# A change to a kernel

A Trainium2 kernel in raw Bass. Each change is traced through the code before it is run; then its result is given, and at the end why.

## The inputs

From the reference program:

~~~python
kernel_name = 'mk_decoder_postln_d2_seqx_r4_1a5188'
~~~

The reference program's inputs, by name, type and shape:

~~~text
x: float32 [8, 256, 256]
ctx_1024: float32 [8, 256, 256]
fside_BxSxS2_0: float32 [8, 256, 256]
mask_Bx1xSxS2_ik1: int32 [8, 1, 256, 256]
mask_Bx1xSxS2_bk0: bool [8, 1, 256, 256]
L0_attn_Wz: float32 [4, 256, 64]
L0_attn_bz: float32 [4, 64]
L0_attn_Wh: float32 [4, 256, 64]
L0_attn_bh: float32 [4, 64]
L0_attn_Wg: float32 [256, 256]
L0_attn_bg: float32 [256]
L0_xattn_Wq: float32 [256, 256]
L0_xattn_bq: float32 [256]
L0_xattn_Wk: float32 [256, 256]
L0_xattn_bk: float32 [256]
L0_xattn_Wv: float32 [256, 256]
L0_xattn_bv: float32 [256]
L0_xattn_Wo: float32 [256, 256]
L0_xattn_bo: float32 [256]
L0_ffn_weight: float32 [256, 256]
L0_ffn_gamma: float32 [256]
L0_ffn_beta: float32 [256]
L1_attn_Wq: float32 [256, 256]
L1_attn_bq: float32 [256]
L1_attn_Wk: float32 [256, 256]
L1_attn_bk: float32 [256]
L1_attn_Wv: float32 [256, 256]
L1_attn_bv: float32 [256]
L1_attn_Wo: float32 [256, 256]
L1_attn_bo: float32 [256]
L1_attn_rel_k: float32 [41, 16]
L1_attn_rel_v: float32 [41, 16]
L1_xattn_Wk: float32 [256, 256]
L1_xattn_bk: float32 [256]
L1_xattn_Wq: float32 [256, 256]
L1_xattn_bq: float32 [256]
L1_xattn_Wv: float32 [256, 256]
L1_xattn_bv: float32 [256]
L1_xattn_Wo: float32 [256, 256]
L1_xattn_bo: float32 [256]
L1_ffn_w_gate: int32 [768, 256]
L1_ffn_w_up: int32 [768, 256]
L1_ffn_w_down: int32 [256, 768]
~~~

## The kernel

This version passes the check below. Parts that the changes do not touch are left out, as marked.

~~~python
from contextlib import ExitStack
import concourse.bass as bass
import numpy as np
from concourse import mybir
F32 = mybir.dt.float32
BF16 = mybir.dt.bfloat16
I32 = mybir.dt.int32
U8 = mybir.dt.uint8
ALU = mybir.AluOpType
ACT = mybir.ActivationFunctionType
AX = mybir.AxisListType
RMAX = bass.bass_isa.ReduceOp.max
RADD = bass.bass_isa.ReduceOp.add
P = 128
B, S, D = 8, 256, 256
H, DH = 16, 16
HID = 768
FT = D // P
TT = S // P
# ... lines 20 to 31 left out
NB = 2 * REL
GRP = 3
NG = (H + GRP - 1) // GRP
COLS = ["bz0", "bz1", "bh0", "bh1", "bg0", "bg1", "x0_bq0", "x0_bq1", "x0_bk0", "x0_bk1",
        "sa_bq0", "sa_bq1", "sa_bk0", "sa_bk1", "x1_bq0", "x1_bq1", "x1_bk0", "x1_bk1",
        "rel_first", "rel_last", "rel_v_last",
        "x0_bv0", "x0_bv1", "sa_bv0", "sa_bv1", "x1_bv0", "x1_bv1"] + [f"head{i}" for i in range(8)]
ROWS = ["x0_bo", "sa_bo", "x1_bo"]
WMATS = ["Wz", "Wh", "Wg", "x0_Wq", "x0_Wk", "x0_Wv", "x0_Wo", "ffn", "sa_Wq", "sa_Wk", "sa_Wv",
         "sa_Wo", "x1_Wq", "x1_Wk", "x1_Wv", "x1_Wo"]
def ge(eng, sem, value):
    if isinstance(value, int) and value <= 0:
        return
    eng.wait_ge(sem, value)
def hold(eng, sem, value):
    if isinstance(value, int) and value <= 0:
# ... lines 48 to 50 left out
class Steps:
    def __init__(self, eng, sem, batch, per):
        self.eng, self.sem, self.start, self.per, self.n = eng, sem, batch * per, per, 0
    def __call__(self, ins):
        self.n += 1
        ins.then_inc(self.sem, 1)
    def wait(self):
        self.eng.wait_ge(self.sem, self.start + self.n)
    def hold(self):
        hold(self.eng, self.sem, self.start + self.n)
    def end(self):
        assert self.n == self.per, (self.n, self.per)
def rolled(eng, body):
    body(0, True, False)
    body(1, True, True)
    with eng.Fori(2, B) as b:
        body(b, True, True)
    body(B, False, True)
def decoder_kernel(nc, xT, ctxT, fside, mask0, mask1, wmats, cols_d, rows_d, gb, gate_up, down,
                   ident_d, rel_win, rel_v_blocks, out, stages=6):
    ctx = ExitStack()
    with ctx:
        def sb(name, shape, dt=F32):
            return ctx.enter_context(nc.sbuf_tensor(name, shape, dt))
        def sem(name):
            return nc.alloc_semaphore(name)
        bank = [ctx.enter_context(nc.psum_tensor(f"bank{i}", [P, 512], F32)) for i in range(8)]
        x_feat = sb("x_feat", [P, FT, B * S])
# ... lines 79 to 81 left out
        W = {n: w_all_mats[:, i, :, :] for i, n in enumerate(WMATS)}
# ... lines 83 to 90 left out
        kA = sb("kA", [P, FT, S])
# ... lines 92 to 102 left out
        y_sb = sb("y_sb", [P, TT, D])
        st = sb("st", [P, TT, 6])
        mv = sb("mv", [P, TT, 2])
        ve = sb("ve", [P, TT])
        rstd = sb("rstd", [P, TT])
        xn = sb("xn", [P, TT, D])
# ... lines 109 to 112 left out
            i = ROWS.index(name)
            return rows[:, i * D:(i + 1) * D]
        loaded_x0 = sem("loaded_x_first")
        loaded_x = sem("loaded_x_rest")
        loaded_gru = sem("loaded_gru_weights")
        loaded_c = sem("loaded_c")
        loaded_w = sem("loaded_w")
        loaded_small = sem("loaded_small")
        const_made = sem("const_made")
        N_SMALL = 5 + 1
        skew = nc.dram_tensor("skew_scratch", (B, TT, H, P, EW), F32, kind="Internal").ap()
        band = nc.dram_tensor("band_scratch", (B, TT, H, P, WIN), F32, kind="Internal").ap()
# ... lines 125 to 143 stand in the diff
                last = dve.bn_aggr(mv[:, t, :], st[:, t, :])
            step(last)
# ... lines 146 to 161 stand in the diff
        def transpose_tiles(pe, dst, src, done):
            dv = dst[:, :].rearrange("p (f t) -> p f t", f=FT)
            for i in range(TT):
                for j in range(FT):
                    last = pe.transpose(dv[:, j, i * P:(i + 1) * P], src[:, i, j * P:(j + 1) * P],
                                        ident[:, :])
            last.then_inc(done, 1)
        def project_cols(pe, dst, w, rhs, done):
            for m in range(FT):
                for k in range(FT):
                    last = pe.matmul(dst[:, m * S:(m + 1) * S], w[:, k, m * P:(m + 1) * P],
                                     rhs[:, k, :], start=(k == 0), stop=(k == FT - 1))
            last.then_inc(done, 1)
        def project_rows(pe, dst, src, w, bias, done):
            for t in range(TT):
                for k in range(FT):
                    last = pe.matmul(dst[:, t * D:(t + 1) * D], src[:, k, t * P:(t + 1) * P],
                                     w[:, k, :], start=(k == 0), stop=(k == FT - 1 and bias is None))
                if bias is not None:
                    last = pe.matmul(dst[:, t * D:(t + 1) * D], ones[:, :], bias, start=False,
# ... lines 182 to 207 left out
        bias = sb("bias", [P, TT, S])
# ... lines 209 to 216 left out
        with nc.Block(no_gpsimd_drain=True) as block:
            @block.sync
            def _(sp):
                sp.dma_start(x_feat[:, :, 0:S], xT[:, 0:S].rearrange("(k p) n -> p k n", p=P))\
                    .then_inc(loaded_x0, 16)
                for i, n in enumerate(WMATS[:3]):
                    sp.dma_start(W[n][:, :, :], wmats[i].rearrange("(k p) n -> p k n", p=P))\
                        .then_inc(loaded_gru, 16)
                for k in range(FT):
                    sp.dma_start(x_feat[:, k, S:], xT[k * P:(k + 1) * P, S:]).then_inc(loaded_x, 16)
                for i, n in enumerate(WMATS[3:]):
                    sp.dma_start(W[n][:, :, :], wmats[i + 3].rearrange("(k p) n -> p k n", p=P))\
# ... lines 229 to 244 left out
                dve.memset(vv[:, :, :, DH:DH + 1], 1.0).then_inc(const_made, 1)
                dve.memset(dist[:, 0, :, 0:ZPAD], 0.0).then_inc(zeros_made, 1)
        gz_mm, gh_mm, gg_mm, gy_mm, gx_mm = (sem(f"gru_{n}_mm") for n in "zhgyx")
        g_tanh, g_gate, g_h, g_y = sem("gru_tanh"), sem("gru_gate"), sem("gru_h"), sem("gru_yT")
        g_steps, g_stat, g_rstd, g_xn = (sem(f"gru_{n}") for n in ("steps", "stat", "rstd", "xn"))
        g_half, g_evac, g_kept = sem("gru_half"), sem("gru_evac"), sem("gru_kept")
        g_zsteps = sem("gru_zsteps")
        hbias = sb("hbias", [P, 4])
        th, za, zz = q_full, kA, kB
        hb, hh, tg, yT = Sx[:, 0, :, :], Sx[:, 1, :, :], Pr[:, 0, :, 0:S], Pr[:, 1, :, 0:S]
        with nc.Block(no_gpsimd_drain=True) as block:
            @block.tensor
            def _(pe):
# ... lines 258 to 267 stand in the diff
                        ge(pe, g_gate, t)
                        project_cols(pe, bank[2], W["Wg"], hh, gg_mm)
# ... lines 270 to 275 stand in the diff
                        ge(pe, g_xn, t)
                        transpose_tiles(pe, bank[3], yT, gy_mm)
# ... lines 278 to 300 stand in the diff
                        ge(act, g_y, t)
                        for m in range(FT):
# ... lines 303 to 313 stand in the diff
                dve.tensor_scalar(hbias[:, 0:2], cols[:, 0:2], 0.5, None, ALU.mult)
                dve.tensor_scalar(hbias[:, 2:4], cols[:, 4:6], 0.5, None, ALU.mult).then_inc(g_half, 1)
                dve.wait_ge(loaded_x0, 16)
                def body(b, head, tail):
# ... lines 318 to 323 stand in the diff
                        dve.wait_ge(gh_mm, b + 1)
                        for m in range(FT):
                            last = dve.scalar_tensor_tensor(
                                out=hb[:, m, :], in0=bank[1][:, m * S:(m + 1) * S],
                                scalar=cols[:, 2 + m:3 + m], in1=zz[:, m, :], op0=ALU.add,
                                op1=ALU.mult)
                        step(last)
                    if tail:
                        t = b - 1
                        step = Steps(dve, g_steps, t, 1)
                        dve.wait_ge(g_gate, t + 1)
                        ge(dve, gy_mm, t)
                        step(dve.scalar_tensor_tensor(out=yT, in0=tg, scalar=1.0, in1=hh,
                                                      op0=ALU.add, op1=ALU.mult))
                        step.wait()
                        dve.scalar_tensor_tensor(out=yT, in0=yT, scalar=0.5, in1=batch(x_feat, t),
                                                 op0=ALU.mult, op1=ALU.add).then_inc(g_y, 1)
                        step.end()
                    if head:
                        zstep.wait()
                        ge(dve, gg_mm, b)
                        for m in range(FT):
                            last = dve.tensor_tensor_scan(hh[:, m, :], za[:, m, :], hb[:, m, :], 0.0,
                                                          ALU.mult, ALU.add)
                        last.then_inc(g_h, 1)
                        zstep.end()
# ... lines 350 to 356 stand in the diff
                with dve.Fori(2, B) as b:
                    body(b, True, True)
                body(B, False, True)
                dve.wait_ge(g_kept, B)
            @block.gpsimd
# ... lines 362 to 368 stand in the diff
                for b in range(B):
                    for t in range(TT):
                        sp.dma_start(skew[b, t, :, :, 0:ZPAD].rearrange("h p e -> p h e"),
                                     dist[:, 0, :, 0:ZPAD]).then_inc(skew_zeroed, 16)
                hold(sp, skew_zeroed, 16 * B * TT)
                hold(sp, loaded_w, 16 * (len(WMATS) - 3))
                hold(sp, loaded_c, 16 * FT)
                hold(sp, rel_in, 16 * 2)
        def ffn():
            s_ = lambda n: sem(f"ffn_{n}")
            stat, rstd_ready, xq_ready, part_max, all_max, w_sum, w_all, scaled = (
                s_(n) for n in ("stat", "rstd", "xq", "part_max", "all_max", "w_sum", "w_all", "scaled"))
# ... lines 381 to 397 left out
            W_ = W["ffn"]
            with nc.Block(no_gpsimd_drain=True) as block:
# ... lines 400 to 404 left out
                def _(dve):
                    step = Steps(dve, w_steps, 0, 8)
                    step(dve.tensor_scalar(wneg, W_[:, :, :], -1.0, None, ALU.mult))
                    step.wait()
                    step(dve.tensor_tensor(absw, W_[:, :, :], wneg, ALU.max))
                    step.wait()
# ... lines 411 to 414 left out
                    step.wait()
                    step(dve.tensor_scalar(wmask, absw, sc[:, 0:1], None, ALU.is_gt))
                    step.wait()
                    step(dve.tensor_tensor(absw, absw, wmask, ALU.mult))
                    step.wait()
# ... lines 420 to 424 left out
                    step.wait()
# ... lines 426 to 428 left out
                    step.wait()
                    step(dve.reciprocal(sc[:, 2:3], sc[:, 1:2]))
                    step.wait()
                    step.end()
                    step = Steps(dve, a_steps, 0, 4)
                    step(dve.tensor_scalar(sc[:, 3:4], wall[:, 1:2], sc[:, 2:3], None, ALU.mult))
                    dve.wait_ge(gb_in, 16)
                    with dve.Fori(0, B) as b:
                        st_ = Steps(dve, stat, b, 3)
                        for t in range(TT):
                            last = dve.bn_stats(st[:, t, :], x_tok[:, b, t, :])
                        st_(last)
                        st_.hold()
                        for t in range(TT):
                            last = dve.bn_aggr(mv[:, t, :], st[:, t, :])
                        st_(last)
                        st_.wait()
                        st_(dve.tensor_scalar(ve[:, :], mv[:, :, 1], EPS, None, ALU.add))
                        r_ = Steps(dve, r_steps, b, 3)
                        for t in range(TT):
                            last = dve.scalar_tensor_tensor(out=y_sb[:, t, :], in0=x_tok[:, b, t, :],
                                                            scalar=mv[:, t, 0:1], in1=norm_gb[:, 0, :],
                                                            op0=ALU.subtract, op1=ALU.mult)
                        r_(last)
                        r_.wait()
                        dve.wait_ge(rstd_ready, b + 1)
                        for t in range(TT):
                            last = dve.scalar_tensor_tensor(out=x_aff[:, b, t, :], in0=y_sb[:, t, :],
                                                            scalar=rstd[:, t:t + 1], in1=norm_gb[:, 1, :],
                                                            op0=ALU.mult, op1=ALU.add)
                        r_(last)
                        r_.wait()
# ... lines 461 to 466 left out
                    step.wait()
                    step(dve.reciprocal(sc[:, 5:6], sc[:, 4:5]))
                    step(dve.tensor_scalar(sc[:, 3:4], sc[:, 3:4], sc[:, 4:5], None, ALU.mult))
                    step.wait()
                    step.end()
                @block.gpsimd
                def _(pool):
# ... lines 474 to 477 left out
                    with pool.Fori(0, B) as b:
                        pool.wait_ge(stat, 3 * b + 3)
                        pool.tensor_tensor(rstd[:, :], ve[:, :], neghalf[:, :], ALU.pow)\
                            .then_inc(rstd_ready, 1)
                    pool.wait_ge(part_max, 1)
                    pool.partition_all_reduce(pmax[:, 1:2], pmax[:, 0:1], P, RMAX).then_inc(all_max, 1)
            qt_mm, y_mm, xt_mm, q_sb, xt_sb, q_steps, n_steps, rstd2, xn_ready, kept = (
                s_(n) for n in ("qt_mm", "y_mm", "xt_mm", "q_sb", "xt_sb", "q_steps", "n_steps", "rstd2",
                                "xn", "kept"))
            qt = bank[0][:, 0:TT * D // 2].bitcast(BF16).rearrange("p (f t) -> p f t", f=FT)
            qu, qv = Sx[:, 0, :, :], Sx[:, 1, :, :]
            with nc.Block(no_gpsimd_drain=True) as block:
                @block.vector
                def _(dve):
                    def body(b, head, tail):
                        if head:
                            step = Steps(dve, q_steps, b, 3)
                            step(dve.tensor_scalar(qu, x_aff[:, b, :, :], sc[:, 5:6], QMAX, ALU.mult, ALU.min))
                            step.wait()
                            step(dve.tensor_scalar(qv, qu, -QMAX, MAGIC, ALU.max, ALU.add))
                            step.wait()
                            ge(dve, qt_mm, b)
                            step(dve.tensor_scalar(q_tok[:, 0, :, :], qv, MAGIC, None, ALU.subtract))
                            step.end()
                        if tail:
                            t = b - 1
                            norm_begin(dve, n_steps, t, y_mm, t + 1, bank[1], True, sc[:, 3:4])
                            norm_end(dve, rstd2, t, xn_ready, [(xt_mm, t), (kept, t)])
                    rolled(dve, body)
                    dve.wait_ge(kept, B)
                @block.gpsimd
                def _(pool):
                    with pool.Fori(0, B) as b:
                        keep_batch(pool, b, n_steps, rstd2, xn_ready, kept)
                @block.scalar
                def _(act):
                    def body(b, head, tail):
                        if head:
                            act.wait_ge(qt_mm, b + 1)
                            ge(act, y_mm, b)
                            act.activation(q_feat[:, 0, :, :], qt, ACT.Copy).then_inc(q_sb, 1)
                        if tail:
                            t = b - 1
                            hold(act, xt_mm, t + 1)
                            act.activation(batch(x_feat, t),
                                           bank[2][:, :].rearrange("p (f t) -> p f t", f=FT), ACT.Copy)\
                                .then_inc(xt_sb, 1)
                    rolled(act, body)
                @block.tensor
                def _(pe):
                    def body(b, head, tail):
                        if head:
                            pe.wait_ge(q_steps, 3 * b + 3)
                            ge(pe, q_sb, b)
                            for i in range(TT):
                                for j in range(FT):
                                    last = pe.transpose(qt[:, j, i * P:(i + 1) * P],
                                                        q_tok[:, 0, i, j * P:(j + 1) * P], ident_bf[:, :])
                            last.then_inc(qt_mm, 1)
                            pe.wait_ge(q_sb, b + 1)
                            ge(pe, xn_ready, b)
                            project_rows(pe, bank[1], q_feat[:, 0, :, :], tern, None, y_mm)
                        if tail:
                            t = b - 1
                            pe.wait_ge(xn_ready, t + 1)
                            ge(pe, xt_sb, t)
                            transpose_tiles(pe, bank[2], xn, xt_mm)
                    rolled(pe, body)
        def swiglu():
            s_ = lambda n: sem(f"glu_{n}")
            g_mm, u_mm, th_sb, prod, h_sb, y_mm, n_steps, rstd2, xn_ready, stored, w_dq, g_steps = (
                s_(n) for n in ("gate_mm", "up_mm", "tanh", "product", "hidden", "y_mm", "n_steps", "rstd2",
                                "xn", "stored", "w_dequant", "g_steps"))
# ... lines 551 to 555 left out
            g_banks, u_banks = bank[0:PAIRS], bank[5:5 + PAIRS]
            with nc.Block(no_gpsimd_drain=True) as block:
                @block.tensor
                def _(pe):
                    pe.wait_ge(w_dq, 3)
                    def body(b, head, tail):
                        if head:
                            for j in range(PAIRS):
                                for w_, banks, done, free in ((wg, g_banks, g_mm, prod),
                                                              (wu, u_banks, u_mm, h_sb)):
                                    ge(pe, free, PAIRS * (b - 1) + j + 1)
                                    dst = banks[j]
                                    for i in range(2):
                                        for k in range(FT):
                                            m = 2 * j + i
                                            last = pe.matmul(dst[:, i * S:(i + 1) * S],
                                                             w_[:, k, m * P:(m + 1) * P],
                                                             x_feat[:, k, bass.ds(b * S, S)],
                                                             start=(k == 0), stop=(k == FT - 1))
                                    last.then_inc(done, 1)
                                if j == 0 and tail:
                                    down_product(b - 1)
                        elif tail:
                            down_product(b - 1)
                    def down_product(t):
                        pe.wait_ge(h_sb, PAIRS * (t + 1))
                        ge(pe, n_steps, 4 * t - 3)
                        for tt in range(TT):
                            for k in range(HT):
                                last = pe.matmul(bank[4][:, tt * D:(tt + 1) * D],
# ... lines 586 to 588 left out
                    rolled(pe, body)
                @block.scalar
                def _(act):
                    def body(b):
                        for j in range(PAIRS):
                            n = PAIRS * b + j
                            act.wait_ge(g_mm, n + 1)
                            ge(act, prod, n if j == 0 else n - 1)
                            act.activation(tanh[j % 2], g_banks[j][:, :].rearrange("p (i t) -> p i t", i=2),
                                           ACT.Tanh, scale=0.5).then_inc(th_sb, 1)
                    body(0)
                    with act.Fori(1, B) as b:
                        body(b)
                @block.vector
                def _(dve):
                    def norm(t):
                        norm_begin(dve, n_steps, t, y_mm, t + 1, bank[4], True)
                        norm_end(dve, rstd2, t, xn_ready, [(stored, 16 * t)])
                    for w_ in (wg, wu, wd):
                        dve.tensor_scalar(w_, w_.bitcast(I32), 1.0 / 127.0, None, ALU.mult).then_inc(w_dq, 1)
                    def body(b, head, tail):
                        if head:
                            for j in range(PAIRS):
                                n = PAIRS * b + j
                                dve.wait_ge(th_sb, n + 1)
                                ge(dve, h_sb, n if j == 0 else n - 1)
                                dve.scalar_tensor_tensor(
                                    out=gt[j % 2], in0=tanh[j % 2], scalar=1.0,
                                    in1=g_banks[j][:, :].rearrange("p (i t) -> p i t", i=2),
                                    op0=ALU.add, op1=ALU.mult).then_inc(prod, 1)
                                dve.wait_ge(prod, n + 1)
                                dve.wait_ge(u_mm, n + 1)
                                if j == 0:
                                    ge(dve, y_mm, b)
                                dve.scalar_tensor_tensor(
                                    out=hid[:, 2 * j:2 * j + 2, :], in0=gt[j % 2], scalar=0.5,
                                    in1=u_banks[j][:, :].rearrange("p (i t) -> p i t", i=2),
                                    op0=ALU.mult, op1=ALU.mult).then_inc(h_sb, 1)
                                if j == 0 and tail:
                                    norm(b - 1)
                        elif tail:
                            norm(b - 1)
                    rolled(dve, body)
                @block.gpsimd
                def _(pool):
                    with pool.Fori(0, B) as b:
                        pool.wait_ge(n_steps, 4 * b + 4)
                        pool.tensor_tensor(rstd[:, :], ve[:, :], neghalf[:, :], ALU.pow)\
                            .then_inc(rstd2, 1)
                @block.sync
                def _(sp):
                    with sp.Fori(0, B) as b:
                        hold(sp, xn_ready, b + 1)
                        sp.dma_start(out[b].rearrange("(t p) f -> p t f", p=P), xn[:, :, :])\
                            .then_inc(stored, 16)
                    hold(sp, stored, 16 * B)
        def relative_logits():
# ... lines 646 to 650 left out
            HP = H // FT
            def copies(eng, b, mine):
                for m in range(FT):
                    eng.wait_ge(r_mm, TT * (FT * b + m) + mine + 1)
                    ge(eng, r_out[m][mine], 16 * b)
                    src = bank[TT * m + mine][:, 0:HP * NB].rearrange("p (h w) -> p h w", h=HP)
                    for lo, hi, s in ((0, NB, src),
                                      (NB, RW, src[:, :, NB - 1:NB].broadcast_to([P, HP, RW - NB]))):
# ... lines 659 to 661 left out
            with nc.Block(no_gpsimd_drain=True) as block:
                @block.vector
                def _(dve):
                    qc = cols[:, COLS.index("sa_bq0"):COLS.index("sa_bq0") + 2]
                    dve.tensor_tensor(dv[:, :], dv2[:, 0, :], dv2[:, 1, :], ALU.subtract)
                    for i in range(HP):
                        dve.tensor_scalar(rel_blocks[:, i * NB:(i + 1) * NB], rel_rows[:, :],
                                          col("rel_first"), col(f"head{i}"), ALU.subtract, ALU.mult)
                    last = dve.tensor_scalar(qb[:, 0:2], qc, INV_SCALE, None, ALU.mult)
                    last.then_inc(prep, 1)
                    def body(b):
                        copies(dve, b, 0)
                    body(0)
                    with dve.Fori(1, B) as b:
                        body(b)
                @block.scalar
                def _(act):
                    act.wait_ge(prep, 1)
                    def body(b):
                        act.wait_ge(q_mm, b + 1)
                        ge(act, r_mm, FT * TT * b)
                        for m in range(FT):
                            last = act.activation(q_full[:, m, :], bank[7][:, m * S:(m + 1) * S],
                                                  ACT.Identity, bias=qb[:, m:m + 1], scale=INV_SCALE)
                        last.then_inc(q_sb, 1)
                        copies(act, b, 1)
                    body(0)
                    with act.Fori(1, B) as b:
                        body(b)
                @block.tensor
                def _(pe):
                    pe.wait_ge(prep, 1)
                    def body(b):
                        project_cols(pe, bank[7], W["sa_Wq"], batch(x_feat, b), q_mm)
                        pe.wait_ge(q_sb, b + 1)
                        for m in range(FT):
                            for t in range(TT):
                                ge(pe, r_sb[t], FT * (b - 1) + m + 1)
                                pe.matmul(bank[TT * m + t][:, 0:HP * NB], q_full[:, m, t * P:(t + 1) * P],
                                          rel_blocks[:, :], start=True, stop=True).then_inc(r_mm, 1)
                    body(0)
                    with pe.Fori(1, B) as b:
                        body(b)
                @block.sync
                def _(sp):
                    with sp.Fori(0, B) as b:
# ... lines 708 to 717 left out
        def attention(name, kind):
            rel = kind == "relative"
            kv = x_feat if rel else c_feat
            wq, wk, wv, wo = (W[f"{name}_W{c}"] for c in "qkvo")
# ... lines 722 to 730 left out
            n_steps, stat, rstd_ready, xn_ready, kept = (
                s_(n) for n in ("norm_steps", "stat", "rstd", "xn", "kept"))
# ... lines 733 to 741 left out
            mis = {n: bank[6 + i % 2] for i, n in enumerate(("q", "k", "v", "at", "y", "xt"))}
            if rel:
                T = dict(back=1, normed=2, ct01=3, ct01_sb=4, ct2=4, ct2_sb=5, w2=5, w2_sb=6, at=7, at_sb=8,
                         y=8, stat=9, xn=10, xt=11, xt_sb=12, q=10, k=12)
            else:
                T = dict(back=1, normed=2, at=3, at_sb=4, y=5, stat=6, xn=8, xt=9, xt_sb=10, q=7, k=11)
            OT_LOW = 10
            HP = H // FT
            def stepped(eng, first, body):
# ... lines 751 to 753 left out
                with eng.Fori(2, B - 1) as b:
# ... lines 755 to 757 left out
            with nc.Block(no_gpsimd_drain=True) as block:
                @block.tensor
                def _(pe):
                    pe.wait_ge(prep, 1)
                    def scores(b, h):
# ... lines 763 to 768 left out
                        dst = bank[h % 2]
# ... lines 770 to 775 left out
                    def turn(b, h):
                        pe.wait_ge(p_exp, H * b + h + 1)
                        ge(pe, pt_sb[h % 2], H // 2 * b + h // 2)
                        dst = bank[2 + h % 2]
# ... lines 780 to 784 left out
                    def weigh(b, h):
# ... lines 786 to 790 left out
                        if h == 8 and isinstance(b, int) and b == 0:
                            pe.wait_ge(bias_sb, 1)
                        g, c = h % 4, h // 4 % 2
                        for k in range(TT):
                            last = pe.matmul(bank[4 + h // 8][VW * g:VW * (g + 1), c * S:(c + 1) * S],
# ... lines 796 to 798 left out
                    def turn_back(t, cur):
# ... lines 800 to 802 left out
                        for tt in range(TT):
                            for j in range(H // 4):
                                o = j % 2 * S + tt * P
                                last = pe.transpose(bank[6 + tt][:, j * P:(j + 1) * P],
                                                    OT[:, j // 2, o:o + P], ident[:, :])
                        last.then_inc(back_mm, 1)
                    def turn_bands(t, r):
# ... lines 810 to 815 left out
                        for i in range(4):
# ... lines 817 to 819 left out
                            last = pe.transpose(bank[7 - r % 2][0:n, i * P:(i + 1) * P],
                                                bnd[:, tt, o:o + n], ident[:, :])
                        last.then_inc(ct_mm, 1)
                    def rel_values(t):
                        pe.wait_ge(ct_sb, 3 * t + 3)
                        for tt in range(TT):
                            for g in range(NG):
                                heads = min(GRP, H - GRP * g)
                                n, o = heads * NB, (tt * H + g * GRP) * DH
                                last = pe.matmul(bank[6][:, o:o + heads * DH], bT[0:n, tt * NG + g, :],
                                                 dv[0:n, 0:heads * DH], start=True, stop=True)
                        last.then_inc(w2_mm, 1)
                    def tail_steps(t, cur):
# ... lines 833 to 838 left out
                        def turn_x():
                            pe.wait_ge(xn_ready, t + 1)
                            transpose_tiles(pe, mis["xt"], xn, xt_mm)
                        steps = [(T["back"], lambda: turn_back(t, cur))]
                        if rel:
                            steps += [(T["ct01"], lambda: turn_bands(t, 0)), (T["ct01"], lambda: turn_bands(t, 1)),
                                      (T["ct2"], lambda: turn_bands(t, 2)), (T["w2"], lambda: rel_values(t))]
                        return steps + [(T["at"], turn_attn), (T["y"], project_out), (T["xt"], turn_x)]
                    def project_q(b):
                        ge(pe, stat, 4 * (b - 2) + 1)
                        project_cols(pe, mis["q"], wq, batch(x_feat, b), q_mm)
                    def project_k(b):
                        ge(pe, xt_sb, b - 1)
                        project_cols(pe, mis["k"], wk, batch(kv, b), k_mm)
# ... lines 853 to 856 left out
                    def first():
# ... lines 858 to 861 left out
                        for m in range(FT):
                            pe.matmul(bank[5][:, 0:D], aT[:, m, 0:P], wo[:, m, :], start=(m == 0), stop=False)
                        pe.matmul(bank[5][:, 0:D], ones[:, :], row(f"{name}_bo"), start=False, stop=True)\
# ... lines 865 to 867 left out
                    def body(b, cur, nxt, tail):
                        steps = tail_steps(b - 1, cur) if tail else []
                        for h in range(H):
                            if cur and h + 2 < H:
                                scores(b, h + 2)
                            if nxt and h + 2 >= H:
                                scores(b + 1, h + 2 - H)
                            if cur:
                                turn(b, h)
                            if nxt and h + 1 == H:
                                project_v(b + 1)
                            if tail and h == 0:
                                weigh(b - 1, H - 1)
                            if cur and h > 0:
                                weigh(b, h - 1)
                            if nxt and h == T["k"]:
                                project_k(b + 1)
                            for at_step, do in steps:
                                if at_step == h:
                                    do()
                            if nxt and h == T["q"]:
                                project_q(b + 1)
                    stepped(pe, first, body)
                @block.scalar
                def _(act):
                    act.wait_ge(prep, 1)
                    def turned(b, h):
                        act.wait_ge(t_mm, H * b + h + 1)
                        ge(act, pv_mm, H * b + h - 1)
                        act.activation(PTs[:, h % 2, :, :],
                                       bank[2 + h % 2][:, :].rearrange("p (k q) -> p k q", k=TT),
                                       ACT.Copy).then_inc(pt_sb[h % 2], 1)
                    def copy_q(b):
                        act.wait_ge(q_mm, b + 1)
                        ge(act, q_split, HP * b)
                        for m in range(FT):
                            last = act.activation(q_full[:, m, :], mis["q"][:, m * S:(m + 1) * S],
                                                  ACT.Identity, bias=qb[:, m:m + 1], scale=INV_SCALE)
                        last.then_inc(q_sb, 1)
                    def copy_ot(b, i):
                        act.wait_ge(pv_mm, H * b + 8 * (i + 1))
                        ge(act, back_mm, b)
                        act.activation(OT[:, i, :], bank[4 + i][:, :], ACT.Copy).then_inc(ot_sb[i], 1)
                    def body(b, cur, nxt, tail):
                        t = b - 1
                        for h in range(H):
                            if cur:
# ... lines 915 to 918 left out
                                for i in range(TT):
                                    last = act.activation(Pr[:, h % 2, i, 0:S], Sx[:, h % 2, i, :], ACT.Exp,
                                                          bias=mx[:, h % 2, i:i + 1], scale=-1.0)
                                last.then_inc(p_exp, 1)
                            if tail and h == 0:
# ... lines 924 to 931 left out
                            if tail:
                                if rel:
                                    for r, at_step in enumerate((T["ct01_sb"], T["ct01_sb"], T["ct2_sb"])):
                                        if h == at_step:
                                            act.wait_ge(ct_mm, 3 * t + r + 1)
                                            ge(act, w2_mm, t)
                                            act.activation(bT[0:GRP * NB, 4 * r:4 * r + 4, :],
                                                           bank[7 - r % 2][0:GRP * NB, :]
# ... lines 940 to 946 left out
                                if h == T["xt_sb"]:
                                    hold(act, xt_mm, t + 1)
                                    act.activation(batch(x_feat, t),
                                                   mis["xt"][:, :].rearrange("p (f t) -> p f t", f=FT),
                                                   ACT.Copy).then_inc(xt_sb, 1)
                    def first():
                        copy_q(0)
                        act.wait_ge(bias_mm, 1)
                        act.activation(bias_rep[:, :], bank[5][:, 0:D], ACT.Copy).then_inc(bias_sb, 1)
                    stepped(act, first, body)
                @block.vector
                def _(dve):
# ... lines 959 to 978 left out
                    def turned(b, h):
                        dve.wait_ge(t_mm, H * b + h + 1)
                        ge(dve, pv_mm, H * b + h - 1)
                        dve.tensor_copy(PTs[:, h % 2, :, :],
                                        bank[2 + h % 2][:, :].rearrange("p (k q) -> p k q", k=TT))\
# ... lines 984 to 1015 left out
                    def build_bias(b):
                        ge(dve, s_max, TT * H * b)
                        if kind == "bias":
                            dve.wait_ge(mask_built, b + 1)
                            dve.wait_ge(bias_in, 16 * (b + 1))
                            dve.tensor_tensor(bias[:, :, :], mask_f[:, :, :], bias_f[:, :, :],
                                              ALU.add).then_inc(bias_built, 1)
                        else:
                            dve.wait_ge(mask_in, 16 * (b + 1))
                            dve.tensor_scalar(bias[:, :, :], mask_b[:, :, :], 0.0, -1e10 * INV_SCALE,
                                              ALU.is_equal, ALU.mult).then_inc(bias_built, 1)
                        dve.wait_ge(bias_built, b + 1)
                    def normalise(t):
                        step = Steps(dve, n_steps, t, 2 if rel else 1)
                        dve.wait_ge(back_mm, t + 1)
                        ge(dve, at_mm, t)
                        ov = [bank[6 + i][:, :].rearrange("p (h v) -> p h v", h=H) for i in range(TT)]
# ... lines 1033 to 1035 left out
                        step.wait()
# ... lines 1037 to 1041 left out
                    def add_relative(t):
                        dve.wait_ge(w2_mm, t + 1)
                        dve.wait_ge(normed, t + 1)
                        step = Steps(dve, n_steps, t, 2)
                        step.n = 1
                        w2v = bank[6][:, :].rearrange("p (t h d) -> p t h d", t=TT, h=H)
# ... lines 1048 to 1052 left out
                        step.wait()
# ... lines 1054 to 1056 left out
                    def body(b, cur, nxt, tail):
                        t = b - 1
                        if cur and not rel:
                            build_bias(b)
                        for h in range(H):
                            if cur:
                                if rel and h % 4 == 0:
                                    for i in range(TT):
                                        dve.wait_ge(d_in[h // 4][i], 16 * (b + 1))
                                ge(dve, p_exp, H * b + h - 1)
                                hold(dve, s_mm, H * b + h + 1)
                                for i in range(TT):
                                    add = dist[:, i, h, :] if rel else bias[:, i, :]
                                    dve.tensor_tensor_reduce(
                                        out=Sx[:, h % 2, i, :], in0=bank[h % 2][:, i * S:(i + 1) * S],
                                        in1=add, scale=-1.0, scalar=3e38, op0=ALU.add, op1=ALU.min,
                                        accum_out=mx[:, h % 2, i:i + 1]).then_inc(s_max, 1)
                            if h == 0:
                                if rel and tail:
                                    cumulate(t, H - 1)
                                if cur:
                                    copy_v(b)
                            elif cur:
                                if rel:
                                    cumulate(b, h - 1)
                                elif h % 2 == 1:
                                    turned(b, h - 1)
                            if nxt and h == T["k"] + 1:
                                copy_k(b + 1, 0)
                            if nxt and h == H - 1:
                                copy_k(b + 1, 1)
                            if tail:
                                if h == T["normed"]:
                                    normalise(t)
                                if rel and h == T["w2_sb"]:
                                    add_relative(t)
                                if h == T["stat"]:
                                    dve.wait_ge(biased, t + 1)
                                    norm_begin(dve, stat, t, y_mm, t + 1, mis["y"], True)
                                if h == T["xn"]:
                                    norm_end(dve, rstd_ready, t, xn_ready, [(xt_mm, t), (kept, t)])
# ... lines 1098 to 1101 left out
                    dve.wait_ge(kept, B)
                @block.gpsimd
                def _(pool):
                    def stage(b):
# ... lines 1106 to 1109 left out
                        pool.tensor_copy(v_src[:, :, :], batch(kv, b)).then_inc(v_staged, 1)
# ... lines 1111 to 1136 left out
                def store_bands(sp, load):
                    def stores(b, load_next):
                        for h in range(H):
                            hold(sp, c_sb, H * b + h + 1)
                            for t, src in enumerate((cw0[:, h % 2, :], cw1[:, h % 2, P - REL:S + REL])):
                                sp.dma_start(band[b, t, h, :, :], src).then_inc(c_out[h % 2][t], 16)
# ... lines 1143 to 1157 left out
                def _(sp):
# ... lines 1159 to 1171 left out
                    else:
                        def load(b, only=None):
                            for c in range(H // 4) if only is None else (only,):
                                if only is not None:
                                    hold(sp, s_max, TT * (H * (b - 1) + 4 * c + 4))
                                for t in range(TT):
                                    first, width = (REL, P + REL) if t == 0 else (0, P + REL)
                                    lo = 0 if t == 0 else P - REL
                                    src = skewed(b, t, 4 * c, first, width)
# ... lines 1181 to 1283 left out
~~~

## The check

Each version is built for the chip and then run in the instruction-level simulator with its race detector on. The run must end, and the outputs must be finite and agree with the reference within bounds. A version can fail by a data race, a semaphore race, a deadlock, NaN or inf, wrong values, a read of memory that it has not written, or a refusal by the build. The simulator fills memory that was never written with NaN and refuses most reads of bytes that still belong to an earlier tile.

## Change 1, to the kernel above

~~~diff
--- before.py
+++ after.py
@@ -125,19 +125,19 @@
         def batch(t, b):
             return t[:, :, bass.ds(b * S, S)]
         def norm_begin(dve, sem_steps, b, y_ready, y_ready_at, y, with_residual, res_scale=None):
-            step = Steps(dve, sem_steps, b, 4)
+            step = Steps(dve, sem_steps, b, 4 if with_residual else 3)
             ge(dve, y_ready, y_ready_at)
             yv = y[:, :].rearrange("p (t f) -> p t f", t=TT)
+            src = y_sb if with_residual else yv
             if res_scale is not None:
                 step(dve.scalar_tensor_tensor(out=y_sb[:, :, :], in0=yv, scalar=res_scale,
                                               in1=x_tok[:, b, :, :], op0=ALU.mult, op1=ALU.add))
             elif with_residual:
                 step(dve.tensor_tensor(y_sb[:, :, :], yv, x_tok[:, b, :, :], ALU.add))
-            else:
-                step(dve.tensor_copy(y_sb[:, :, :], yv))
-            step.wait()
+            if with_residual:
+                step.wait()
             for t in range(TT):
-                last = dve.bn_stats(st[:, t, :], y_sb[:, t, :])
+                last = dve.bn_stats(st[:, t, :], src[:, t, :])
             step(last)
             step.hold()
             for t in range(TT):
@@ -146,16 +146,16 @@
             step.wait()
             step(dve.tensor_scalar(ve[:, :], mv[:, :, 1], EPS, None, ALU.add))
             step.end()
-        def norm_end(dve, rstd_ready, b, xn_ready, free_waits):
+        def norm_end(dve, rstd_ready, b, xn_ready, free_waits, y=y_sb):
             for s, v in free_waits:
                 ge(dve, s, v)
             dve.wait_ge(rstd_ready, b + 1)
             for t in range(TT):
-                last = dve.tensor_scalar(xn[:, t, :], y_sb[:, t, :], mv[:, t, 0:1], rstd[:, t:t + 1],
+                last = dve.tensor_scalar(xn[:, t, :], y[:, t, :], mv[:, t, 0:1], rstd[:, t:t + 1],
                                          ALU.subtract, ALU.mult)
             last.then_inc(xn_ready, 1)
-        def keep_batch(pool, b, stat, rstd_ready, xn_ready, kept):
-            pool.wait_ge(stat, 4 * b + 4)
+        def keep_batch(pool, b, stat, rstd_ready, xn_ready, kept, steps=4):
+            pool.wait_ge(stat, steps * (b + 1))
             pool.tensor_tensor(rstd[:, :], ve[:, :], neghalf[:, :], ALU.pow).then_inc(rstd_ready, 1)
             hold(pool, xn_ready, b + 1)
             pool.tensor_copy(x_tok[:, b, :, :], xn[:, :, :]).then_inc(kept, 1)
@@ -258,10 +258,10 @@
                 pe.wait_ge(loaded_x0, 16)
                 pe.wait_ge(loaded_gru, 16 * 3)
                 pe.wait_ge(loaded_small, 48)
+                def z_product(b):
+                    ge(pe, g_tanh, b)
+                    project_cols(pe, bank[0], W["Wz"], batch(x_feat, b), gz_mm)
                 def body(b, head, tail):
-                    if head:
-                        ge(pe, g_tanh, b)
-                        project_cols(pe, bank[0], W["Wz"], batch(x_feat, b), gz_mm)
                     if tail:
                         t = b - 1
                         pe.wait_ge(g_h, t + 1)
@@ -270,6 +270,8 @@
                     if head:
                         ge(pe, g_h, b)
                         project_cols(pe, bank[1], W["Wh"], batch(x_feat, b), gh_mm)
+                    if not isinstance(b, int) or 0 < b < B - 1:
+                        z_product(b + 1)
                     if tail:
                         t = b - 1
                         pe.wait_ge(g_y, t + 1)
@@ -278,23 +280,26 @@
                         pe.wait_ge(g_xn, t + 1)
                         ge(pe, g_evac, t)
                         transpose_tiles(pe, bank[4], xn, gx_mm)
+                z_product(0)
                 body(0, True, False)
                 pe.wait_ge(loaded_x, 16 * FT)
+                z_product(1)
                 body(1, True, True)
-                with pe.Fori(2, B) as b:
+                with pe.Fori(2, B - 1) as b:
                     body(b, True, True)
+                body(B - 1, True, True)
                 body(B, False, True)
             @block.scalar
             def _(act):
                 act.wait_ge(g_half, 1)
+                def z_tanh(b):
+                    act.wait_ge(gz_mm, b + 1)
+                    ge(act, g_zsteps, 2 * (b - 1) + 1)
+                    for m in range(FT):
+                        last = act.activation(th[:, m, :], bank[0][:, m * S:(m + 1) * S],
+                                              ACT.Tanh, bias=hbias[:, m:m + 1], scale=0.5)
+                    last.then_inc(g_tanh, 1)
                 def body(b, head, tail):
-                    if head:
-                        act.wait_ge(gz_mm, b + 1)
-                        ge(act, g_h, b)
-                        for m in range(FT):
-                            last = act.activation(th[:, m, :], bank[0][:, m * S:(m + 1) * S],
-                                                  ACT.Tanh, bias=hbias[:, m:m + 1], scale=0.5)
-                        last.then_inc(g_tanh, 1)
                     if tail:
                         t = b - 1
                         act.wait_ge(gg_mm, t + 1)
@@ -303,11 +308,20 @@
                             last = act.activation(tg[:, m, :], bank[2][:, m * S:(m + 1) * S],
                                                   ACT.Tanh, bias=hbias[:, 2 + m:3 + m], scale=0.5)
                         last.then_inc(g_gate, 1)
+                    if not isinstance(b, int) or b < B - 1:
+                        z_tanh(b + 1)
+                    if tail:
                         hold(act, gx_mm, t + 1)
                         act.activation(batch(x_feat, t),
                                        bank[4][:, :].rearrange("p (f t) -> p f t", f=FT), ACT.Copy)\
                             .then_inc(g_evac, 1)
-                rolled(act, body)
+                z_tanh(0)
+                body(0, True, False)
+                body(1, True, True)
+                with act.Fori(2, B - 1) as b:
+                    body(b, True, True)
+                body(B - 1, True, True)
+                body(B, False, True)
             @block.vector
             def _(dve):
                 dve.wait_ge(loaded_small, 48)
@@ -318,6 +332,7 @@
                     if head:
                         zstep = step = Steps(dve, g_zsteps, b, 2)
                         dve.wait_ge(g_tanh, b + 1)
+                        ge(dve, g_h, b)
                         dve.tensor_scalar(za[:, :, :], th[:, :, :], -0.5, 0.5, ALU.mult, ALU.add)
                         step(dve.tensor_scalar(zz[:, :, :], th[:, :, :], 0.5, 0.5, ALU.mult, ALU.add))
                         step.wait()
@@ -350,7 +365,8 @@
                     if tail:
                         t = b - 1
                         norm_begin(dve, g_stat, t, gy_mm, t + 1, bank[3], False)
-                        norm_end(dve, g_rstd, t, g_xn, [(gx_mm, t), (g_kept, t)])
+                        norm_end(dve, g_rstd, t, g_xn, [(gx_mm, t), (g_kept, t)],
+                                 bank[3][:, :].rearrange("p (t f) -> p t f", t=TT))
                 body(0, True, False)
                 dve.wait_ge(loaded_x, 16 * FT)
                 body(1, True, True)
@@ -362,7 +378,7 @@
             def _(pool):
                 pool.wait_ge(const_made, 5)
                 with pool.Fori(0, B) as b:
-                    keep_batch(pool, b, g_stat, g_rstd, g_xn, g_kept)
+                    keep_batch(pool, b, g_stat, g_rstd, g_xn, g_kept, 3)
             @block.sync
             def _(sp):
                 hold(sp, zeros_made, 1)
~~~

### Trace

1. Hunks in order.
 - `norm_begin`: 3 steps instead of 4 without a residual; `bn_stats` then reads `yv` (the PSUM bank). Touches `y_sb`, `st`, the step semaphore.
 - `norm_end` takes `y=y_sb`; `keep_batch` takes `steps=4`.
 - PE: `z_product` (bank[0], `gz_mm`, `g_tanh`) leaves the head and runs one batch ahead; loop becomes `Fori(2, B - 1)` plus `body(B - 1)`.
 - ACT: `z_tanh` one batch ahead, guard `g_h >= b` becomes `g_zsteps >= 2*(b-1)+1`; same peeling. Touches `th`.
 - DVE: `ge(dve, g_h, b)` before `za`; GRU `norm_end` reads bank[3].
 - Pool: `keep_batch(..., 3)`.

2. Does the step count agree? GRU: `Steps(.., t, 3)`; stats n=1, `step.hold()` on 3t+1, aggr n=2, `step.wait()` on 3t+2, `ve` n=3, and `end` asserts 3. Pool waits 3*(b+1): batch 0 gives 3, batch 3 gives 12, batch 7 gives 24; DVE posts exactly these. The calls in `ffn`, `swiglu` and `attention` pass `True`, keep 4 steps, and `keep_batch` in ffn keeps the default 4. Both sides match.

3. Does anything read `y_sb` in the GRU without a writer? `bn_stats` uses `src = yv`, and `norm_end` gets `bank[3][:, :].rearrange("p (t f) -> p t f", t=TT)`. The default `y=y_sb` is evaluated after `y_sb = sb(...)`. No reader of `y_sb` is left in this phase.

4. Operands: `bn_stats` has one PSUM fp32 input of 256 elements. The `tensor_scalar` has one PSUM tensor and two SBUF pointer scalars, both fp32. The Trainium skill's PSUM page lets VectorE take one tensor input from PSUM, and pointer scalars do not count. The output goes to `xn` in SBUF. Legal. Layout: the transpose writes `dv[:, j, i*P..]` with j the token tile and i the feature tile, so "(t f)" with t=2 is the right view.

5. Bank[3] now stays live until `norm_end`. Can PE overwrite it, or touch the bank during the read? PE transposes batch t after `ge(pe, g_xn, t)`, where `g_xn` reaches t with the last `tensor_scalar` of batch t-1. At t=0 nothing precedes it; at t=1 it needs 1; at t=7 it needs 7. The first of the two `tensor_scalar` instructions has no increment of its own, but VectorE is a strict FIFO and both read the bank before that last completion. Only bank[4] is written after `pe.wait_ge(g_xn, t + 1)`. ACT has no line on bank[3]. The longer life is covered.

6. With the copy and its wait removed, are `st`, `mv`, `ve` still ordered? The input of `bn_stats` comes from PE through `ge(dve, y_ready, y_ready_at)`, that is `gy_mm >= t+1`, so the copy's wait served only the removed read. `mv` of batch t-1 is read by `norm_end`; before `bn_aggr` of batch t, DVE passes `step.wait()` on `g_steps` for the later `yT` instruction, which lies behind that read in the queue. `ve` is read by Pool, and `norm_end` waited `g_rstd >= t` before. `rstd` is rewritten by Pool only after `hold(pool, xn_ready, b + 1)` of the previous batch.

7. Count of z products. PE: `z_product(0)`, `z_product(1)`, body(1) gives 2, loop b=2..6 gives 3..7, body(7) fails `0 < 7 < 7`, body(8) none. Eight, once each, ascending. ACT: `z_tanh(0)`, body(0) gives 1, body(1) gives 2, loop gives 3..7, body(7) fails `7 < 7`. Eight. Tail batches: 0, 1..5, 6, 7 on both engines. `z_product(1)` stands after `pe.wait_ge(loaded_x, 16 * FT)`, so columns from S onward have arrived.

8. Bank[0]: product b+1 waits `g_tanh >= b+1`, posted after ACT's last read of product b. Product 1 waits 1, product 7 waits 7. ACT reads product b after `gz_mm >= b+1`. Ordered both ways.

9. `th`: may ACT overwrite it while DVE reads? `z_tanh(b)` needs `g_zsteps >= 2b-1`: batch 1 needs 1, batch 2 needs 3, batch 7 needs 13. DVE increments by two per batch, so 2(b-1)+1 is the `zz` instruction of batch b-1. `za` read `th` earlier on the same FIFO queue. Could the value be met by another increment? One engine posts them in order and `hb` of batch b-2 makes only 2b-2. `hb` reads `zz`, not `th`. The lower guard is enough for `th`.

10. What did the old `g_h >= b` also protect? `za` and `zz`, since DVE was held through `g_tanh`. `za` of batch b-1 is read by the scan; now `ge(dve, g_h, b)` precedes the write, and `g_h` is posted by the scan's last instruction. `zz` of batch b-1 is read by `hb`, already passed by `zstep.wait()`. The new `za` is read by the scan only after `zstep.wait()` at 2b+2. The removed wait is replaced where it mattered.

11. `x_feat`: product b+1 reads batch b+1. ACT writes batch b-1 after `gx_mm >= b`, which comes after that batch's Wz, Wh and `yT` reads through `g_y`. Disjoint from the early product.

12. Can the new order lock? Start: PE z(0), Wh(0), then z(1) waits `g_tanh 1` from `z_tanh(0)`. ACT `z_tanh(1)` waits `gz_mm 2` and `g_zsteps 1`; DVE gives the latter after `g_tanh 1`. DVE needs `gh_mm 1`, which is issued, then scans to `g_h 1`.
 PE body(1): Wg(0), Wh(1), z(2) waiting `g_tanh 2` from `z_tanh(1)`. ACT body(1): gate tanh on `gg_mm 1`, then `z_tanh(2)` on `gz_mm 3` and `g_zsteps 3`. DVE body(1): `g_tanh 2` gives zz (3), `gh_mm 2` gives hb, `g_gate 1` gives `g_y 1`, `gg_mm 1` lets scan 1 go. None needs ACT's evacuation.

13. Middle, b=4: PE z(5) needs `g_tanh 5`, posted by `z_tanh(4)` in ACT body(3), before its `hold(act, gx_mm, 3)`. ACT `z_tanh(5)` needs zz of batch 4 (`g_zsteps 9`), which needs `g_tanh 5` and `g_h 4`. PE then needs `g_y 4`: DVE gets it from `g_gate 4` and `gh_mm 5`, both before PE's transposes. `g_evac >= 3` comes from ACT body(3), whose `gx_mm 3` PE posted in body(3). No cycle. End: body(7) runs Wh(7) without a product ahead; DVE takes `g_tanh 8`; body(8) runs only tail 7. DVE still loops to B with the same per-batch order, and `g_kept` reaches 8.

14. PE's neighbours: Wh(b) into bank[1] keeps `g_h >= b`, after `hb` was read; Wg keeps `g_gate >= t`. Values are arithmetically unchanged.

15. Weighing: no race, count error or cycle found. The riskiest new access is the late read of bank[3] in `norm_end`, closed by `ge(pe, g_xn, t)`; next is the early `th` write, closed by `ge(act, g_zsteps, 2 * (b - 1) + 1)`. The forecast is that the version will pass.

Verdict before the run: it passes the check (chance of passing: 93 in 100).

### Result

The version passed the check.

## Why change 1 passed

A near version failed with a data race:

~~~text
RaceCondition: Single-core race (core 0)
WRITE(kA) without proper synchronization with prior op READ(kA) which is DVE instruction #13, but this WRITE is only synchronized with DVE instructions through #12.
Prior Instruction I-334 : DVE TensorScalarPtr wait:S[gru_zsteps]>=2 out=[dt.float32@Sx_set+512:[[1024, 128], [1, 256]]] in=[dt.float32@kA_set:[[512, 128], [1, 256]], 0, dt.float32@Sx_set:[[1024, 128], [1, 256]]] op0=AluOpType.mult reverse0=False op1=AluOpType.add reverse1=False apply_transpose=False is_tensor_scalar_addr=False is_scalar_tensor_tensor=True is_tensor_tensor_scan=True negate_second_output=False 
[cut]
~~~

From that version to this one:

~~~diff
--- before.py
+++ after.py
@@ -333,4 +333,5 @@
                         zstep = step = Steps(dve, g_zsteps, b, 2)
                         dve.wait_ge(g_tanh, b + 1)
+                        ge(dve, g_h, b)
                         dve.tensor_scalar(za[:, :, :], th[:, :, :], -0.5, 0.5, ALU.mult, ALU.add)
                         step(dve.tensor_scalar(zz[:, :, :], th[:, :, :], 0.5, 0.5, ALU.mult, ALU.add))
~~~

The change moves z products and tanh one batch ahead. `z_tanh` drops `ge(act, g_h, b)` for `ge(act, g_zsteps, 2 * (b - 1) + 1)`, which protects `th` only. In the earlier kernel DVE's `dve.wait_ge(g_tanh, b + 1)` implied `g_h >= b`, so the scan of batch b-1 had finished reading `za` before it was rewritten. With the new guard, `g_tanh` 2 needs only `g_zsteps` 1, which the batch 0 `zz` instruction posts before that batch's scan.

The added `ge(dve, g_h, b)` restores the order. At batch 1 it waits for 1, posted by the second scan of batch 0, before `za` is written.

The near version lacks only this line. Its message names a read of `kA`, which is `za` (`th, za, zz = q_full, kA, kB`). The reader waits `gru_zsteps>=2` and writes `Sx_set+512`, so it is the m=0 scan of batch 0, writing `hh`. The racing write is synchronised through DVE instruction #12, while the read is #13. The cut message does not name the writer; it is likely the first `dve.tensor_scalar(za[:, :, :], ...)` of batch 1. The rule, in line with the message, is that a VectorE instruction's overwrite of what an earlier VectorE instruction reads needs synchronization covering that read (a wait or an explicit drain), even though both are on one engine.

On a chip. No chip run of this version is shown, and a pass in the simulator leaves that open.

The trace in hindsight. The forecast was right. Step 10 decided it: it asked what else the old `g_h` guard protected and closed `za` with `ge(dve, g_h, b)`. The near run confirms that this line is needed. Recounted: `z_tanh(b)` waits 2b-1, so 1, 3 and 13 for batches 1, 2 and 7; eight z products; Pool waits 3, 12 and 24. Step 10 leaves out `hb`, which the batch b-1 scan also reads; its rewrite is covered by `gh_mm >= b + 1`, since PE issues that product after `ge(pe, g_h, b)`. The pass settles, for the simulator, the doubts on the longer life of bank[3], the three-step count and a lock. Step 2 speaks of attention, but its Pool side lies in left-out lines, as do the declarations of `q_full`, `kB` and `Sx`.

To carry over. When a producer is moved ahead and its wait weakened to cover only its own buffer, list every buffer the old wait protected through the chain, also those rewritten on another engine than the one that waited, and find a wait that covers each, directly or through a chain.
